# A change to a kernel

A Trainium2 kernel in raw Bass. Each change is traced through the code before it is run; then its result is given, and at the end why.

## The inputs

The reference program's inputs, by name, type and shape:

~~~text
x: float32 [1, 2048, 256]
ctx_768: float32 [1, 1601, 192]
mask_BxS2_bf1: bool [1, 1601]
L0_xattn_g_norm: float32 [256]
L0_xattn_null_kv: float32 [2, 64]
L0_xattn_Wq: float32 [256, 1024]
L0_xattn_Wkv: float32 [192, 2048]
L0_xattn_Wout: float32 [1024, 256]
L0_xattn_g_out: float32 [256]
L0_ffn_k0: bool [512, 1024]
L0_ffn_k1: bool [1024, 1024]
L0_ffn_k2: bool [1024, 256]
L0_ffn_s0: float32 []
L0_ffn_s1: float32 []
L0_ffn_s2: float32 []
~~~

## The kernel

This version passes the check below. Parts that the changes do not touch are left out, as marked.

~~~python
from contextlib import ExitStack
from itertools import islice
import concourse.bass as bass
from concourse import mybir
F32 = mybir.dt.float32
F32R = mybir.dt.float32r
U8 = mybir.dt.uint8
ALU = mybir.AluOpType
ACT = mybir.ActivationFunctionType
AX = mybir.AxisListType
P = 128
SEQ, DIM = 2048, 256
CTX, CDIM = 1601, 192
HEADS, HD = 16, 64
INNER = HEADS * HD
PAIRS = HEADS // 2
QT = SEQ // P
QB, QW = 4, 512
DC = DIM // P
KEYS = CTX + 1
KT = (KEYS + P - 1) // P
KPAD = KT * P
NULL_TILE, NULL_ROW = CTX // P, CTX % P
CAUG = CDIM + 2
C1 = CAUG - P
KCH = KPAD // 4
# ... lines 27 to 31 left out
SW = QW // 2
FF = 1024
# ... lines 34 to 45 left out
CT_N = (KT + 1) // 2
# ... lines 47 to 49 left out
V_CUT = 6 * P
PARTS = {0: [("T1", 0), ("T3", 0)], 1: [("W", 0)], 2: [("W", 1)], 3: [("T1", 1), ("T3", 1)]}
K_AT, Q_AT, MX_AT, L_AT, C_AT = (4, 5, 6, 10), (11, 14, 18, 19), (21, 3, 8, 16), (9, 15, 22, 2), (17, 18)
# ... lines 53 to 60 left out
    at = MXJ - 1 if plain else REST_AT[qb]
# ... lines 62 to 91 left out
        for job in jobs:
# ... lines 93 to 95 left out
        if last and c in C_AT:
# ... lines 97 to 102 left out
PLAN_LAST, X_LAST, Y_LAST, _ = plan_pair(False, True)
# ... lines 104 to 113 left out
        for job in (("XT", 2 * c), ("XT", 2 * c + 1), ("Q", c)):
# ... lines 115 to 118 left out
    for job in ahead:
# ... lines 120 to 124 left out
    for job in order:
        if job[0] in ("CT", "XT", "V", "P"):
# ... lines 127 to 155 left out
    return next(y for at in plan for y, job in at["spare"] if job == ("L", dn, qb))
def seeds_until(step):
    k, odd = divmod(step, 2)
    if k < ALL_BY_VECTOR:
        return k + 1, 2 * k + 1 + odd
    return ALL_BY_VECTOR + 2 * (k - ALL_BY_VECTOR) + 1 + odd, 2 * ALL_BY_VECTOR
# ... lines 162 to 172 left out
CHAIN_N = len(ORDER)
def rows(g):
    return slice(HD * g, HD * g + HD)
# ... lines 176 to 181 stand in the diff
    m_dram = nc.dram_tensor("m_scratch", [PAIRS, QB, 2, QW], F32, kind="Internal").ap()
    r_dram = nc.dram_tensor("r_scratch", [PAIRS, QB, 2, QW], F32, kind="Internal").ap()
    with ExitStack() as es:
        def psum(name, shape):
            return es.enter_context(nc.psum_tensor(name, shape, F32))
        def sem(name):
            return es.enter_context(nc.semaphore(name))
        start = (nc.sbuf_base + 63) // 64 * 64
        at = {"": start}
        def sb(name, shape, dt=F32, region=""):
            size = 1
            for n in shape[1:]:
                size *= n
            size = (size * (1 if dt == U8 else 4) + 63) // 64 * 64
            t = nc.alloc_sbuf_tensor_at(name, shape, dt, offset=at[region])
            at[region] += size
            return t
        ident = sb("ident", [P, P])
        ones = sb("ones", [P, HD])
# ... lines 201 to 205 left out
        keybias = sb("keybias", [P, KT])
        gcol = sb("gcol", [P, DC])
# ... lines 208 to 210 left out
        mx = sb("mx", [P, 2, HD])
        rowbuf = [sb(f"rowbuf{r}", [8, P]) for r in range(2)]
        at["shift"] = at[""]
        shift = [sb(f"shift{r}", [P, 2, QW]) for r in range(2)]
# ... lines 215 to 223 stand in the diff
            ql.append(sb(f"ql{u}", [P, SEQ], F32R))
            kh.append(sb(f"kh{u}", [P, KPAD], F32R))
            kl.append(sb(f"kl{u}", [P, KPAD], F32R))
# ... lines 227 to 243 stand in the diff
        wv0 = sb("wv0", [P, INNER], region="head")
        wv1 = sb("wv1", [P, INNER], region="head")
        vsb = [sb(f"vsb{r}", [P, INNER], region="head") for r in range(2)]
        ctxA = sb("ctxA", [P, KT, CAUG], region="head")
        assert at["head"] <= end_early
        xs = sb("xs", [P, QT, DIM], region="head")
        mask8 = sb("mask8", [KT, P], U8, region="head")
        maskf = sb("maskf", [KT, P], region="head")
        grow = sb("grow", [DC, P], region="head")
        m13 = sb("m13", [P, KT], region="head")
        st = sb("st", [P, QT, 6], region="head")
# ... lines 255 to 260 stand in the diff
        k2raw = sb("k2raw", [P, FK, DIM], U8, region="spent")
        gout = sb("gout", [P, DIM], region="spent")
        wo_sb = sb("wo_sb", [P, PAIRS, DIM], region="spent")
        at["sum"] = at["spent"]
        hf = [sb(f"hf{r}", [P, QW], region="spent") for r in range(2)]
        assert at["spent"] <= end_tail0, (at["spent"], end_tail0)
        xres = sb("xres", [P, QT, DIM], region="tail0")
        w0 = sb("w0", [P, DC, FF], F32R, region="tail0")
        w1 = [sb("w1_0", [P, FF], F32R, region="tail0")]
# ... lines 270 to 273 left out
        assert at["tail0"] <= end_spent, (at["tail0"], end_spent)
        at["late"] = end_all
        attn = [sb(f"attn{r}", [P, DIM], region="spent") for r in range(2)]
        assert at["spent"] <= end_tail0, (at["spent"], end_tail0)
        at["odd"] = end_all + (FK - 2) * FF * 4
        w1 += [sb(f"w1_{k}", [P, FF], F32R, region="late") for k in range(1, FK)]
        otb = sb("otb", [P, PAIRS, QW], region="late")
        acc_d = sb("acc_d", [P, 2, QW], region="sum")
# ... lines 282 to 292 stand in the diff
        ylo = sb("ylo", [P, DC, QW], F32R, region="tail1")
        h0hi = sb("h0hi", [P, FK, QW], F32R, region="tail1")
        assert at["tail1"] <= end_early
        h0lo = sb("h0lo", [P, FK, QW], F32R, region="tail1")
        assert at["tail1"] <= end_early + 3 * 2 * QW * 4
# ... lines 298 to 300 left out
        assert at["tail1"] <= end_all, (at["tail1"], end_all)
# ... lines 302 to 314 left out
        ps_tr = ps_c = [ps_s[0][:, g, :] for g in range(2)]
# ... lines 316 to 319 left out
        ld_ctx = [sem(f"ld_ctx{c}") for c in range(3)]
        ld_mask, ld_x, ld_g = sem("ld_mask"), [sem(f"ld_x{c}") for c in range(4)], sem("ld_g")
        ld_wv, ld_null_k = sem("ld_wv"), sem("ld_null_k")
# ... lines 323 to 328 stand in the diff
        null_set = sem("null_set")
        maskf_made, maskT_made, m13_made, keybias_made = sem("maskf_made"), sem("maskT_made"), sem("m13_made"), sem("keybias_made")
        flag_made = sem("flag_made")
        ctx_masked = sem("ctx_masked")
        tr_made, tr_free = sem("tr_made"), sem("tr_free")
# ... lines 334 to 338 left out
        w_loaded = [sem(f"w_loaded{u}") for u in range(2)]
# ... lines 340 to 386 left out
        def y_bank(c, j, pair):
            return ps_o[j % 2] if pair is None else ps_o[spare_bank(c)[0]]
        def slot(u, s):
            return (STEPS * u + s) % RING
        FIRST_PAIR, LAST_PAIR = (0, 0, 0), (PAIRS - 1, (PAIRS - 1) // 2, (PAIRS - 1) % 2)
        def after(pair):
            if pair is None:
# ... lines 394 to 396 left out
        def pair_loop(eng, body):
            body(FIRST_PAIR, PLAN_FIRST, True, False)
            for n in range(1, PAIRS - 1):
                body((n, n // 2, n % 2), PLAN, False, False)
            body(LAST_PAIR, PLAN_LAST, False, True)
        def turns_before(b):
            return 0 if isinstance(b, int) and b == 0 else 8 * b - 4
# ... lines 404 to 413 stand in the diff
            for h in range(2):
                tiles = slice(h * half, (h + 1) * half)
                sp.dma_start(ctxA[:, tiles, 0:CDIM], ctx_in[0, h * half * P:(h + 1) * half * P, :].rearrange("(t p) c -> p t c", p=P)).then_inc(ld_ctx[h], 16)
            sp.wait_ge(clear_ctx, 2)
            sp.dma_start(mask8[0:NULL_TILE, :], mask[0, 0:NULL_TILE * P].rearrange("(t p) -> t p", p=P)).then_inc(ld_mask, 16)
            sp.dma_start(mask8[NULL_TILE:KT, 0:NULL_ROW], mask[:, NULL_TILE * P:CTX]).then_inc(ld_mask, 16)
            sp.dma_start(ctxA[0:NULL_ROW, NULL_TILE, 0:CDIM], ctx_in[0, NULL_TILE * P:CTX, :]).then_inc(ld_ctx[2], 16)
            sp.dma_start(grow[:, :], g_norm.rearrange("(c p) -> c p", p=P)).then_inc(ld_gn, 16)
            def load_x(c):
                sp.dma_start(xs[:, 4 * c:4 * c + 4, :], x[0, c * QW:(c + 1) * QW, :].rearrange("(t p) d -> p t d", p=P)).then_inc(ld_x[c], 16)
# ... lines 424 to 446 stand in the diff
            def store_shift(n, qb):
                b = blocks(n, qb)
                sp.wait_ge(row_made, b + 1)
                sp.dma_start(m_dram[n, qb].rearrange("g (t w) -> (g t) w", w=P), rowbuf[qb % 2][:, :]).then_inc(shift_stored, 16)
            def spread_shift(n, qb):
# ... lines 452 to 457 left out
                sp.dma_start(shift[qb % 2][:, :, :], m_dram[n, qb].unsqueeze(0).broadcast_to([P, 2, QW])).then_inc(shift_set[qb], 16)
# ... lines 459 to 461 left out
            def store_sums(n, qb):
                b = blocks(n, qb)
                sp.wait_ge(s_copied, b + 1)
                for g in range(2):
                    sp.dma_start(s_dram[n, qb, g].rearrange("(h w) -> h w", w=SW), s_sb[g * HD:g * HD + HD:32, :]).then_inc(s_stored, 16)
# ... lines 467 to 474 left out
            def spread_rec(n, qb):
                b = blocks(n, qb)
                sp.wait_ge(r_stored, 16 * (b + 1))
                for g in range(2):
                    sp.dma_start(rb[rows(g), :], r_dram[n, qb, g, :].unsqueeze(0).broadcast_to([HD, QW])).then_inc(r_loaded, 16)
            def store_o(n, qb):
                sp.wait_ge(norm_done, blocks(n, qb) + 1)
                sp.dma_start(o_dram[n, :, qb * QW:(qb + 1) * QW], o_sb[qb % 2][:, :]).then_inc(o_stored[qb % 2], 16)
# ... lines 483 to 488 stand in the diff
                    store_v(job[1] // 2)
                    stores += 1
                    if stores == 1:
                        spread_shift(0, 0)
                elif job[0] == "MX":
# ... lines 494 to 496 left out
            sp.dma_start(vp[0][NULL_ROW:NULL_ROW + 1, NULL_TILE, :].rearrange("a (h d) -> a h d", h=2),
                         null_kv[1:2, :].unsqueeze(1).broadcast_to([1, 2, HD])).then_inc(v_loaded[0], 16)
            for r in range(2):
# ... lines 500 to 505 stand in the diff
                n, half, u = pair
                nn, nhalf, nu = after(pair)
                if not last:
                    sp.wait_ge(q_lo, QB * (n + 1))
                    sp.wait_ge(k_lo, 4 * (n + 1))
                    load_pair_weights(sp, nn, nu)
# ... lines 512 to 514 left out
                if not last:
                    sp.dma_start(vp[nu][:, :, :], v_dram[nn]).then_inc(v_loaded[nu], 16)
# ... lines 517 to 530 left out
                if last:
                    sp.wait_ge(o_stored[0], 16 * (2 * PAIRS - 1))
# ... lines 533 to 539 left out
                if last:
                    sp.wait_ge(y0_var, 2)
                    sp.wait_ge(o_stored[1], 16 * (2 * PAIRS - 1))
# ... lines 543 to 562 left out
            for r in range(2):
                sp.wait_ge(o_stored[r], 16 * 2 * PAIRS)
# ... lines 565 to 573 left out
        def _(gp):
            gp.memset(ctxA[:, NULL_TILE, :], 0.0).then_inc(clear_ctx, 1)
            gp.memset(mask8[:, :], 0).then_inc(clear_ctx, 1)
            gp.memset(ident[:, :], 0.0).then_inc(ident_made, 1)
            gp.wait_ge(ident_made, 1)
            gp.affine_select(out=ident[:, :], in_=ident[:, :], compare_op=ALU.not_equal, fill=1.0, base=0,
                             pattern=[[-1, P]], channel_multiplier=1).then_inc(ident_made, 1)
            gp.memset(ones[:, :], 1.0).then_inc(init, 1)
            gp.wait_ge(init, 1)
# ... lines 583 to 598 stand in the diff
            def add(n, u, qb, k):
                b = blocks(n, qb)
                chain, tiles = adds_of(b)[k]
                sum_to = acc_odd[:, :, :] if chain else acc[qb % 2][:, :, :]
                terms = [prob[:, slot(u, KT * qb + kt), :, :] for kt in tiles]
# ... lines 604 to 612 left out
                gp.tensor_tensor(sum_to, terms[0], terms[1], ALU.add).then_inc(sums_p, 1)
            def normalise_o(n, qb):
# ... lines 615 to 617 left out
                gp.tensor_tensor(o_sb[qb % 2][:, :], o_sb[qb % 2][:, :], rb[:, :], ALU.mult).then_inc(norm_done, 1)
            def root_of_block_0(r):
                gp.wait_ge(y0_var, 2 + r)
                gp.tensor_scalar(y0var[r][:, :], y0mv[r][:, :, 1], EPS, None, ALU.add).then_inc(y0_root, 1)
                gp.tensor_scalar(y0nm[r][:, :], y0mv[r][:, :, 0], -1.0, None, ALU.mult).then_inc(y0_root, 1)
# ... lines 623 to 625 left out
                gp.tensor_tensor(y0nm[r][:, :], y0nm[r][:, :], y0rs[r][:, :], ALU.mult).then_inc(y0_root, 1)
            def body(pair, plan, first, last):
                n, half, u = pair
                for qb in range(QB):
                    adds = adds_of(blocks(n, qb))
                    for k in range(len(adds)):
# ... lines 632 to 635 left out
                        add(n, u, qb, k)
                        if qb == 0 and k == 0 and not first:
                            normalise_o(n - 1, 2)
                    if qb == 0 and not first:
                        normalise_o(n - 1, 3)
# ... lines 641 to 649 stand in the diff
            def root(i, r, n):
                gp.wait_ge(cv_made, n + 1)
                gp.tensor_tensor(cve[i % 2][:, r:r + 1], cmv[i % 2][:, r, 1:2], epscol[:, :], ALU.add).then_inc(cve_made, 1)
# ... lines 653 to 663 left out
        def _(act):
            act.sem_inc(p_made, S_BUFS)
            act.sem_inc(f_free, 3)
            def spare(c, j, job, pair):
                at = y_count(j, pair)
                ps = y_bank(c, j, pair)
                if job[0] in "KQ":
                    nxt, _, nu = after(pair)
                    act.wait_ge(y_job_made, at + 1)
                    if job[0] == "K":
                        cols = slice(job[2] * KCH, (job[2] + 1) * KCH)
                        act.activation(kh[nu][:, cols], ps[:, 0:KCH], ACT.Copy).then_inc(k_hi, 1)
                    else:
                        cols = slice(job[2] * QW, (job[2] + 1) * QW)
                        act.activation(qh[nu][:, cols], ps[:, :], ACT.Copy).then_inc(q_hi, 1)
                elif job[0] == "MX":
# ... lines 680 to 685 left out
                    act.activation(rowbuf[qb % 2][:, :], ps[0:8, 0:P], ACT.Copy, scale=-1.0).then_inc(row_made, 1)
                    act.wait_ge(row_made, b + 1)
                    act.sem_inc(y_job_free, 1)
                else:
# ... lines 690 to 694 left out
                    act.activation(s_sb[:, :], ps[:, 0:SW], ACT.Copy).then_inc(s_copied, 1)
                    act.wait_ge(s_copied, b + 1)
                    act.sem_inc(y_job_free, 1)
            def copy_o(n, qb, first):
# ... lines 699 to 702 left out
                act.activation(o_sb[qb % 2][:, :], ps_o[qb % 2][:, :], ACT.Copy).then_inc(o_copied, 1)
            def evac_v(h):
                kt, half = h // 2, h % 2
                act.wait_ge(vh_made, h + 1)
                if half == 0 and kt >= 2:
                    act.wait_ge(v_stored[kt % 2], 16 * (kt // 2))
                    act.wait_ge(vp0_filled, kt - 1)
                act.activation(vsb[kt % 2][:, half * 512:(half + 1) * 512], ps_v[h % 2],
                               ACT.Copy).then_inc(vh_free, 1)
# ... lines 712 to 717 left out
            def high_part(what, r):
                cols = slice(V_CUT, KPAD) if r else slice(0, V_CUT)
                if what == "W":
                    act.wait_ge(ld_wv, 48)
                    act.activation(whi[r][:, :], (wv1 if r else wv0)[:, :], ACT.Copy).then_inc(v_hi, 1)
                elif what == "T1":
                    act.wait_ge(tr_free, CT_N)
                    act.activation(chi0[:, cols], cT0[:, cols], ACT.Copy).then_inc(v_hi, 1)
                else:
                    act.activation(c1[rows(0), cols], cT1[rows(0), cols], ACT.Copy).then_inc(v_hi, 1)
            act.wait_ge(init, 5)
            act.activation(preload[:, 0:1], epscol[:, :], ACT.Sqrt)
            for n, job in HEAD:
                if job[0] == "CT":
                    i = job[1]
                    tiles = min(2, KT - 2 * i)
                    cols = slice(2 * i * P, (2 * i + tiles) * P)
                    act.wait_ge(tr_made, i + 1)
                    act.activation(cT0[:, cols], ps_tr[i % 2][:, 0:tiles * P], ACT.Copy)
                    act.activation(cT1[:, cols], ps_tr[i % 2][0:C1, 2 * P:(2 + tiles) * P], ACT.Copy).then_inc(tr_free, 1)
                    if i >= CT_N - 2:
                        root()
                elif job[0] == "P":
                    high_part(*job[1:])
                elif job[0] == "XT":
                    t = 2 * job[1]
# ... lines 744 to 757 stand in the diff
                        act.wait_ge(gcol_made, 1)
            def load_ffn_weights(i):
                if i == 0:
                    act.wait_ge(k_lo, 4 * PAIRS)
                    act.wait_ge(q_lo, QB * PAIRS)
                    act.dma_start(k1raw[:, :, :], k1.rearrange("(c p) n -> p c n", p=P)).then_inc(ld_raw, 16)
                elif i == 1:
                    act.dma_start(k0raw[:, :, :], k0.rearrange("(c p) n -> p c n", p=P)).then_inc(ld_raw, 16)
                elif i == 2:
                    act.dma_start(k2raw[:, :, :], k2.rearrange("(c p) n -> p c n", p=P)).then_inc(ld_raw, 16)
                elif i == 3:
                    act.dma_start(wo_sb[:, :, :], wout.rearrange("(c p) n -> p c n", p=P)).then_inc(ld_wo, 16)
                else:
                    act.dma_start(gout[:, :], g_out.unsqueeze(0).broadcast_to([P, DIM])).then_inc(ld_gout, 16)
            def last_sums():
                act.wait_ge(y_job_made, y_count(Y_LAST, LAST_PAIR) + 1)
                act.wait_ge(s_stored, 32 * (QB * PAIRS - 1))
                act.activation(s_sb[:, :], ps_last[:, 0:SW], ACT.Copy).then_inc(s_copied, 1)
            def scale_block_0(r, tiles):
                act.wait_ge(y0_root, 4 * (r + 1))
                for t in tiles:
                    act.activation(y0[:, t, :], (xres if r else y0)[:, t, :], ACT.Identity, bias=y0nm[r][:, t:t + 1],
                                   scale=y0rs[r][:, t:t + 1]).then_inc(y0_scaled, 1)
            def seed(n, c):
                if CYCLES * n + c >= ALL_BY_VECTOR:
                    return
                for s in (2 * c, 2 * c + 1):
                    qb, kt = s // KT, s % KT
# ... lines 786 to 794 left out
                    act.activation(ps_s[s % S_BUFS][:, heads, :], shift[qb % 2][:, heads, :], ACT.Copy).then_inc(seeded_a, 1)
            def body(pair, plan, first, last):
# ... lines 797 to 799 left out
                for c in range(CYCLES):
                    for s in (2 * c, 2 * c + 1):
                        kt = s % KT
# ... lines 803 to 851 left out
            def round_y(b, t):
                act.wait_ge(t_made, turns_before(b) + t + 1)
                act.activation(yhi[:, :, t * P:(t + 1) * P], ps_t[t % 2][:, 0:DIM].rearrange("p (c q) -> p c q", c=DC),
                               ACT.Copy).then_inc(yhi_made, 1)
# ... lines 856 to 858 left out
            def relu(b, j, scale):
# ... lines 860 to 863 left out
                act.activation(hf[j % 2][:, :], ps_f[j % 3], ACT.Relu, scale=scale).then_inc(h_made, 1)
                act.wait_ge(h_made, 16 * b + j + 1)
                act.sem_inc(f_free, 1)
            def tail(b, with_next):
# ... lines 868 to 870 left out
                if start:
                    act.wait_ge(sums_p, sums_until(QB * PAIRS))
                for m in range(8):
                    if start and m in (3, 4):
                        half = slice(4 * (m - 3), 4 * (m - 2))
                        act.activation(w2[:, half, :], k2raw[:, half, :], ACT.Identity, bias=minus_one[:, :], scale=2.0).then_inc(w2_made, 1)
# ... lines 877 to 879 left out
                for m in range(DC):
                    j = 16 + m
                    act.wait_ge(f_made, 18 * b + j + 1)
                    act.activation(fT[m][:, :], ps_f[j % 3], ACT.Copy, scale=s2x8[:, :]).then_inc(fT_made, 1)
                    act.wait_ge(fT_made, DC * b + m + 1)
# ... lines 885 to 892 left out
        def _(dve):
# ... lines 894 to 898 left out
            dve.wait_ge(ld_mask, 32)
            dve.tensor_copy(maskf[:, :], mask8[:, :]).then_inc(maskf_made, 1)
            dve.wait_ge(maskT_made, 1)
# ... lines 902 to 909 stand in the diff
            dve.tensor_copy(gcol[:, :], ps_o[1][:, 0:DC]).then_inc(gcol_made, 1)
            for i in range(CT_N):
                if 2 * i == NULL_TILE:
                    dve.wait_ge(ld_ctx[2], 16)
                elif 2 * i % (NULL_TILE // 2) == 0:
                    dve.wait_ge(ld_ctx[4 * i // NULL_TILE], 16)
                for kt in range(2 * i, min(2 * i + 2, KT)):
                    masked = dve.tensor_scalar(ctxA[:, kt, 0:CDIM], ctxA[:, kt, 0:CDIM], m13[:, kt:kt + 1], None, ALU.mult)
# ... lines 918 to 926 left out
            def normalise(c):
# ... lines 928 to 931 left out
                for t in range(4 * c, 4 * c + 4):
                    dve.tensor_scalar(xs[:, t, :], xs[:, t, :], mv[:, t, 0:1], rs[:, t:t + 1],
                                      ALU.subtract, ALU.mult).then_inc(ln_out, 1)
            def rest_of_keys(c, j, pair):
                nxt, _, nu = after(pair)
                cols = slice(c * KCH, (c + 1) * KCH)
                ps = y_bank(K_AT[c], j, pair)
                dve.wait_ge(k_hi, 4 * nxt + c + 1)
                dve.tensor_tensor(kl[nu][:, cols], ps[:, 0:KCH], kh[nu][:, cols].bitcast(F32), ALU.subtract).then_inc(k_lo, 1)
                dve.wait_ge(k_lo, 4 * nxt + c + 1)
                dve.sem_inc(y_job_free, 1)
            def rest_of_queries(c, j, pair):
                nxt, _, nu = after(pair)
                cols = slice(c * QW, (c + 1) * QW)
                ps = y_bank(Q_AT[c], j, pair)
                dve.wait_ge(q_hi, QB * nxt + c + 1)
                dve.tensor_tensor(ql[nu][:, cols], ps[:, :], qh[nu][:, cols].bitcast(F32), ALU.subtract).then_inc(q_lo, 1)
                dve.wait_ge(q_lo, QB * nxt + c + 1)
                dve.sem_inc(y_job_free, 1)
            def maxima(j, job, pair, ps, halves=None):
                dn, qb, i, k = job
                at = x_count(j, pair)
                if k == 0 and pair is not None or qb:
                    dve.wait_ge(mx_made, blocks(0 if pair is None else pair[0] + dn, qb))
                dve.wait_ge(x_made, at + 1)
                if halves is not None:
                    g, h = halves
                    dve.reduce_max(mxh[:, g, i // MXF, i % MXF:i % MXF + 1], ps[:, g, 0:MXW], AX.X).then_inc(x_half_free, 1)
                    dve.reduce_max(mxh[:, h, i // MXF, i % MXF:i % MXF + 1], ps[:, h, 0:MXW], AX.X).then_inc(x_free, 1)
                elif i < MXJ - 1:
                    dve.reduce_max(mxh[:, :, i // MXF, i % MXF], ps[:, :, 0:MXW], AX.X).then_inc(x_free, 1)
                else:
                    dve.reduce_max(mxh[:, :, :, MXF], ps[:, :, 0:4 * MXR].rearrange("p g (t k) -> p g t k", k=MXR), AX.X).then_inc(x_free, 1)
                if k == MXJ - 1:
                    dve.wait_ge(x_free, at + 1)
                    if pair is None:
                        dve.wait_ge(init, 6)
# ... lines 969 to 975 left out
            def normalise_late(qb):
# ... lines 977 to 980 left out
                dve.tensor_tensor(o_sb[qb % 2][:, :], o_sb[qb % 2][:, :], rb[:, :], ALU.mult).then_inc(norm_done, 1)
# ... lines 982 to 988 left out
            def statistics_of_block_0(i, j):
                at = x_count(j, LAST_PAIR)
                dve.wait_ge(x_made, at + 1)
                dve.wait_ge(pv_done, RING + STEPS * (PAIRS - 1))
# ... lines 993 to 997 left out
                for t in range(2 * i, 2 * i + 2):
                    got = dve.bn_aggr(y0mv[0][:, t, :], y0st[:, t, :])
# ... lines 1000 to 1005 stand in the diff
                cols = slice(V_CUT, KPAD) if r else slice(0, V_CUT)
                if what == "W":
                    dve.tensor_tensor(wlo[r][:, :], (wv1 if r else wv0)[:, :], whi[r][:, :].bitcast(F32), ALU.subtract).then_inc(v_lo, 1)
                elif what == "T1":
                    dve.tensor_tensor(clo0[:, cols], cT0[:, cols], chi0[:, cols].bitcast(F32), ALU.subtract).then_inc(v_lo, 1)
                else:
                    dve.tensor_tensor(c1[rows(1), cols], cT1[rows(0), cols], c1[rows(0), cols].bitcast(F32), ALU.subtract).then_inc(v_lo, 1)
# ... lines 1013 to 1015 left out
            for j, job in HEAD:
                if job[0] == "K":
                    rest_of_keys(job[1], j, None)
                    if job[1] == 3:
                        statistics(2)
                        statistics(3)
                        for c in range(1, 4):
# ... lines 1023 to 1028 stand in the diff
                    maxima(j, job[1:], None, head_x(j))
            def attn_block_0(part):
                if part == 0:
# ... lines 1032 to 1034 left out
                    dve.tensor_tensor(y0[:, :, :], y0[:, :, :], gout[:, :].unsqueeze(1).broadcast_to([P, 4, DIM]), ALU.mult).then_inc(y0_step, 1)
                    return
                half = slice(2 * part - 2, 2 * part)
                dve.wait_ge(y0_step, 5)
                dve.tensor_tensor(xres[:, half, :], xres[:, half, :], y0[:, half, :], ALU.add).then_inc(y0_step, 1)
# ... lines 1040 to 1047 left out
            def split_small_weights(q):
                if q == 0:
                    dve.wait_ge(ld_raw, 48)
                    dve.wait_ge(ld_g, 48)
                    dve.wait_ge(pv_done, RING + STEPS * (PAIRS - 1))
                    dve.tensor_scalar(s2x8[:, :], scol[:, 2:3], 8.0, None, ALU.mult).then_inc(s2_made, 1)
                cols = slice(q * DIM, (q + 1) * DIM)
                dve.tensor_tensor(w0[:, :, cols], k0raw[:, 0:DC, cols], k0raw[:, DC:2 * DC, cols], ALU.subtract).then_inc(w0_made, 1)
            def seed(n, c):
                alone = CYCLES * n + c >= ALL_BY_VECTOR
                for s in (2 * c, 2 * c + 1) if alone else (2 * c,):
                    qb, kt = s // KT, s % KT
# ... lines 1060 to 1187 left out
        def _(pe):
# ... lines 1189 to 1194 left out
            def project_v(h, part):
                kt, half = h // 2, h % 2
                keys, cols = slice(kt * P, (kt + 1) * P), slice(half * 512, (half + 1) * 512)
# ... lines 1198 to 1207 left out
                else:
                    pe.matmul(ps_v[h % 2], c1[:, keys], whi[1][:, cols], start=False, stop=False)
                    pe.matmul(ps_v[h % 2], c1[:, keys], wlo[1][:, cols], start=False, stop=True).then_inc(vh_made, 1)
# ... lines 1211 to 1238 left out
            def spare(c, j, job, pair, plan=None):
                at = y_count(j, pair)
                ps = y_bank(c, j, pair)
                if pair is None:
# ... lines 1243 to 1245 left out
                    elif job[0] == "MX":
                        pe.wait_ge(y_job_free, at)
                    elif at >= 2:
                        pe.wait_ge(y_job_free, at - 1)
                else:
                    pe.wait_ge(y_job_free, at)
                    if plan[c]["third"] is not None:
# ... lines 1253 to 1256 left out
                if job[0] == "K":
                    nxt, nhalf, nu = after(pair)
                    i = job[2]
# ... lines 1260 to 1280 stand in the diff
                    n = 0 if pair is None else pair[0] + dn
                    pe.wait_ge(mx_made, blocks(n, qb) + 1)
                    if pair is None:
                        pe.wait_ge(init, 6)
                    pe.matmul(ps[0:HD, 0:P], mx[:, qb % 2, :], ident[:, :], start=True, stop=True).then_inc(y_job_made, 1)
                else:
                    _, dn, qb = job
                    sums(ps, pair[0] + dn, qb)
            def sums(ps, n, qb):
                b = blocks(n, qb)
                terms = [prob[:, slot(n % 2, KT * qb + kt), :, :] for kt in BY_TENSOR.get(b, ())] + [acc[qb % 2]]
                for i, term in enumerate(terms):
                    if i == len(terms) - 1:
                        pe.wait_ge(sums_p, sums_until(b + 1))
                    for q in range(4):
                        cols = slice(q % 2 * SW, (q % 2 + 1) * SW)
                        last = pe.matmul(ps[quarter(q), 0:SW], ones[:, 0:32], term[:, q // 2, cols], start=(i == 0), stop=(i == len(terms) - 1))
                last.then_inc(y_job_made, 1)
            for n, job in HEAD:
                if job[0] == "CT":
# ... lines 1301 to 1304 left out
                    if i >= 2:
                        pe.wait_ge(tr_free, i - 1)
# ... lines 1307 to 1310 left out
                    if i == CT_N - 1:
                        pe.wait_ge(tr_free, CT_N)
                elif job[0] == "XT":
# ... lines 1314 to 1317 left out
                    pe.wait_ge(tr_free, i - 1)
# ... lines 1319 to 1327 left out
                elif job[0] == "SA":
                    if n == HEAD_BESIDE_Q + 1:
                        pe.wait_ge(tr_free, CT_N + XT_N)
# ... lines 1331 to 1337 left out
            def scores(n, u, s):
                qb, kt = s // KT, s % KT
# ... lines 1340 to 1348 left out
            def values(n, u, s, plan, pair):
                qb, kt = s // KT, s % KT
# ... lines 1351 to 1359 left out
            def last_sums(u):
# ... lines 1361 to 1364 left out
                for i, term in enumerate(terms):
                    for q in range(4):
                        cols = slice(q % 2 * SW, (q % 2 + 1) * SW)
# ... lines 1368 to 1505 left out
~~~

## The check

Each version is built for the chip and then run in the instruction-level simulator with its race detector on. The run must end, and the outputs must be finite and agree with the reference within bounds. A version can fail by a data race, a semaphore race, a deadlock, NaN or inf, wrong values, a read of memory that it has not written, or a refusal by the build. The simulator fills memory that was never written with NaN and refuses most reads of bytes that still belong to an earlier tile. The race detector takes semaphore waits and drains, with what follows from them, as order. Queue order serves between TensorE's matmuls and transposes, except in the row-tile case below; on another engine it does not order a compute instruction's write after an earlier compute instruction's read, whatever the distance. It also counts as data races, when nothing orders them, two engines on one PSUM bank and 32-partition quadrant, reads included; two matmuls from different row tiles of one tiling mode into one bank and quadrant; and two Pool instructions in which different Q7 cores both read or both write the same 16 partitions, the cores being counted from each operand's start partition. A wait on an engine's compute instruction covers its earlier compute instructions. Most reads of SBUF or PSUM bytes last written under another tensor's name are refused, padding included.

## Change 1, to the kernel above

~~~diff
--- before.py
+++ after.py
@@ -176,6 +176,8 @@
 def quarter(q):
     return slice(32 * q, 32 * q + 32)
 def xattn_ffn_kernel(nc, x, ctx_in, mask, g_norm, null_kv, wq, wkv, wout, g_out, k0, k1, k2, s0, s1, s2, out):
+    wh_dram = nc.dram_tensor("wh_scratch", [PAIRS, P, 4, P], F32, kind="Internal").ap()
+    wl_dram = nc.dram_tensor("wl_scratch", [PAIRS, P, 4, P], F32, kind="Internal").ap()
     v_dram = nc.dram_tensor("v_scratch", [PAIRS, P, KT, P], F32, kind="Internal").ap()
     o_dram = nc.dram_tensor("o_scratch", [PAIRS, P, SEQ], F32, kind="Internal").ap()
     s_dram = nc.dram_tensor("s_scratch", [PAIRS, QB, 2, QW], F32, kind="Internal").ap()
@@ -215,9 +217,11 @@
         s8, r8 = sb("s8", [P, 8]), sb("r8", [P, 8])
         s_sb, rb = sb("s_sb", [P, SW]), sb("rb", [P, QW])
         o_sb = [sb(f"o_sb{r}", [P, QW]) for r in range(2)]
-        wqp = sb("wqp", [P, DC, P])
-        wkp0 = [sb(f"wkp0_{u}", [P, P]) for u in range(2)]
-        wkp1 = [sb(f"wkp1_{u}", [C1, P]) for u in range(2)]
+        wkp0 = sb("wkp0", [P, P])
+        wkp1 = sb("wkp1", [C1, P])
+        whp = sb("whp", [P, 4, P], F32R)
+        wlp = sb("wlp", [P, 3, P], F32R)
+        wln = sb("wln", [C1, P], F32R)
         qh, ql, kh, kl = [], [], [], []
         def operands(u):
             qh.append(sb(f"qh{u}", [P, SEQ], F32R))
@@ -227,17 +231,21 @@
         at["tail0"] = at[""]
         operands(0)
         at["spent"] = at["raw"] = end_spent = at[""]
-        xT = sb("xT", [P, DC, SEQ])
+        xlo = sb("xlo", [P, DC, SEQ], F32R)
         cT0 = sb("cT0", [P, KPAD])
+        at["c1n"] = at[""]
         cT1 = sb("cT1", [C1, KPAD])
+        c1n = sb("c1n", [C1, KPAD], F32R, region="c1n")
         end_tail0 = at["tail1"] = at["head"] = at[""]
         operands(1)
         end_early = at[""]
         prob = sb("prob", [P, RING, 2, QW])
         end_head = at[""]
+        at["wlo0"] = at[""]
         vp1 = sb("vp1", [P, KT, P])
         at["vp0"] = at[""]
         vp = [sb("vp0", [P, KT, P]), vp1]
+        at["whi"] = at[""]
         acc = [sb(f"acc{r}", [P, 2, QW]) for r in range(2)]
         end_all = at[""]
         assert end_all <= nc.sbuf_usable_end, end_all
@@ -255,6 +263,11 @@
         mv = sb("mv", [P, QT, 2], region="head")
         sd = sb("sd", [P, QT], region="head")
         rs = sb("rs", [P, QT], region="head")
+        null_ind = sb("null_ind", [P, KT], region="head")
+        nk, nkl = sb("nk", [1, P], region="head"), sb("nkl", [1, P], F32R, region="head")
+        at["wrest"] = at["head"]
+        wraw = sb("wraw", [P, 4, INNER], region="head")
+        wrest = sb("wrest", [P, 4, INNER], F32R, region="wrest")
         assert at["head"] <= end_head
         k0raw = sb("k0raw", [P, 2 * DC, FF], U8, region="spent")
         k1raw = sb("k1raw", [P, FK, FF], U8, region="spent")
@@ -282,11 +295,15 @@
         fT = [sb(f"fT{m}", [P, QW], region="shift") for m in range(DC)]
         at["parts"] = end_all
         chi0, clo0, c1 = [sb(name, [P, KPAD], F32R, region="parts") for name in ("chi0", "clo0", "c1")]
+        wst = [sb(f"wst{r}", [P, 4, P], F32R, region="parts") for r in range(2)]
+        nkh = sb("nkh", [1, P], F32R, region="parts")
         assert at["parts"] <= at["odd"]
-        at["parts"] = at["odd"] + FF * 4
-        whi = [sb(f"whi{r}", [P, INNER], F32R, region="parts") for r in range(2)]
-        wlo = [sb(f"wlo{r}", [P, INNER], F32R, region="parts") for r in range(2)]
-        assert at["parts"] <= at["late"]
+        at["xhi"] = at["odd"] + FF * 4
+        xhi = sb("xhi", [P, DC, SEQ], F32R, region="xhi")
+        assert at["xhi"] <= at["late"]
+        at["wlo1"] = at["odd"]
+        whi = [sb(f"whi{r}", [P, INNER], F32R, region="whi") for r in range(2)]
+        wlo = [sb(f"wlo{r}", [P, INNER], F32R, region=f"wlo{r}") for r in range(2)]
         acc_odd = sb("acc_odd", [P, 2, QW], region="odd")
         assert at["late"] <= nc.sbuf_usable_end, (at["late"], nc.sbuf_usable_end)
         yhi = sb("yhi", [P, DC, QW], F32R, region="tail1")
@@ -323,6 +340,9 @@
         init = sem("init")
         v_hi, v_lo, v_null, v_rest = sem("v_hi"), sem("v_lo"), sem("v_null"), sem("v_rest")
         vp0_filled = sem("vp0_filled")
+        ld_wraw, w_split, x_hi, c1n_made = sem("ld_wraw"), sem("w_split"), sem("x_hi"), sem("c1n_made")
+        w_stored = [sem(f"w_stored{r}") for r in range(2)]
+        ld_nk, nk_split, ld_nulls = sem("ld_nk"), sem("nk_split"), sem("ld_nulls")
         ld_gn, gT_made, gcol_made = sem("ld_gn"), sem("gT_made"), sem("gcol_made")
         ident_made = sem("ident_made")
         clear_ctx = sem("clear_ctx")
@@ -404,10 +424,9 @@
         def blocks(n, qb):
             return QB * n + qb
         def load_pair_weights(eng, n, u):
-            c = n * P
-            eng.dma_start(wqp[:, :, :], wq[:, bass.ds(c, P)].rearrange("(c p) n -> p c n", p=P)).then_inc(w_loaded[u], 16)
-            eng.dma_start(wkp0[u][:, :], wkv[0:P, bass.ds(c, P)]).then_inc(w_loaded[u], 16)
-            eng.dma_start(wkp1[u][0:CDIM - P, :], wkv[P:CDIM, bass.ds(c, P)]).then_inc(w_loaded[u], 16)
+            eng.dma_start(whp[:, :, :].bitcast(F32), wh_dram[n]).then_inc(w_loaded[u], 16)
+            eng.dma_start(wlp[:, :, :].bitcast(F32), wl_dram[n, :, 0:3, :]).then_inc(w_loaded[u], 16)
+            eng.dma_start(wln[0:CDIM - P, :].bitcast(F32), wl_dram[n, 0:CDIM - P, 3, :]).then_inc(w_loaded[u], 16)
         @block.sync
         def _(sp):
             half = NULL_TILE // 2
@@ -424,23 +443,35 @@
             load_x(0)
             sp.wait_ge(init, 4)
             row = CDIM - P
-            for u in range(2):
-                sp.dma_start(wkp1[u][row:row + 1, :].rearrange("a (h d) -> a h d", h=2),
-                             null_kv[0:1, :].unsqueeze(1).broadcast_to([1, 2, HD])).then_inc(ld_null_k, 16)
-            load_pair_weights(sp, 0, 0)
+            sp.dma_start(wkp1[row:row + 1, :].rearrange("a (h d) -> a h d", h=2),
+                         null_kv[0:1, :].unsqueeze(1).broadcast_to([1, 2, HD])).then_inc(ld_null_k, 16)
+            sp.dma_start(wkp0[:, :], wkv[0:P, 0:P]).then_inc(w_loaded[0], 16)
+            sp.dma_start(wkp1[0:CDIM - P, :], wkv[P:CDIM, 0:P]).then_inc(w_loaded[0], 16)
+            sp.dma_start(wraw[:, 0:DC, :], wq[:, :].rearrange("(c p) n -> p c n", p=P)).then_inc(w_loaded[0], 16)
             load_x(1)
             sp.dma_start(wv0[:, :], wkv[0:P, INNER:2 * INNER]).then_inc(ld_wv, 16)
             for r in range(2):
                 sp.dma_start(wv1[rows(r), :], wkv[P:CDIM, INNER:2 * INNER]).then_inc(ld_wv, 16)
             load_x(2)
             load_x(3)
+            sp.dma_start(wraw[:, 2, :], wkv[0:P, 0:INNER]).then_inc(ld_wraw, 16)
+            for r in range(2):
+                sp.dma_start(wraw[rows(r), 3, :], wkv[P:CDIM, 0:INNER]).then_inc(ld_wraw, 16)
+            sp.dma_start(nk[:, :].rearrange("a (h d) -> a h d", h=2),
+                         null_kv[0:1, :].unsqueeze(1).broadcast_to([1, 2, HD])).then_inc(ld_nk, 16)
             for c, s in enumerate((s0, s1, s2)):
                 sp.dma_start(scol[:, c:c + 1], s.unsqueeze(0).broadcast_to([P, 1])).then_inc(ld_g, 16)
+            def store_weights(n):
+                sp.wait_ge(w_split, 2 * n + 2)
+                sp.dma_start(wh_dram[n], wst[n % 2][:, :, :].bitcast(F32)).then_inc(w_stored[n % 2], 16)
+                sp.dma_start(wl_dram[n], wrest[:, :, n * P:(n + 1) * P].bitcast(F32)).then_inc(w_stored[n % 2], 16)
             def store_v(kt):
                 sp.wait_ge(vh_free, 2 * (kt + 1))
                 keys = slice(0, NULL_ROW if kt == NULL_TILE else P)
                 sp.dma_start(v_dram[:, keys, kt, :].rearrange("r p d -> p r d"),
                              vsb[kt % 2][keys, :].rearrange("p (r d) -> p r d", d=P)).then_inc(v_stored[kt % 2], 16)
+                if kt < PAIRS - 1:
+                    store_weights(kt + 1)
                 if kt == NULL_TILE:
                     sp.dma_start(v_dram[:, NULL_ROW + 1:P, kt, :].rearrange("r p d -> p r d"),
                                  vsb[kt % 2][NULL_ROW + 1:P, :].rearrange("p (r d) -> p r d", d=P)).then_inc(v_rest, 16)
@@ -483,6 +514,9 @@
             for g in range(2):
                 sp.dma_start(v_dram[:, NULL_ROW, NULL_TILE, rows(g)],
                              null_kv[1:2, :].broadcast_to([PAIRS, HD])).then_inc(v_null, 16)
+            sp.wait_ge(nk_split, 2)
+            sp.dma_start(wln[row:row + 1, :].bitcast(F32), nkh[:, :].bitcast(F32)).then_inc(ld_nulls, 16)
+            sp.dma_start(wln[row + 1:row + 2, :].bitcast(F32), nkl[:, :].bitcast(F32)).then_inc(ld_nulls, 16)
             stores = 1
             for _, job in HEAD:
                 if job[0] == "V" and job[1] % 2 and job[2]:
@@ -500,6 +534,8 @@
                 sp.wait_ge(v_stored[r], 16 * ((KT + 1 - r) // 2))
             sp.wait_ge(v_rest, 16)
             sp.wait_ge(v_null, 32)
+            for r in range(2):
+                sp.wait_ge(w_stored[r], 32 * ((PAIRS - 1 + r) // 2))
             def load_ot(b):
                 sp.dma_start(otb[:, :, :], o_dram[:, :, bass.ds(b * QW, QW)].rearrange("k p q -> p k q")).then_inc(ot_loaded, 16)
             def body(pair, plan, first, last):
@@ -583,16 +619,15 @@
             gp.wait_ge(ident_made, 2)
             gp.wait_ge(clear_ctx, 2)
             gp.sem_inc(init, 1)
-            for u in range(2):
-                gp.memset(wkp1[u][CDIM - P:C1, :], 0.0).then_inc(init, 1)
+            gp.memset(wkp1[CDIM - P:C1, :], 0.0).then_inc(init, 2)
             gp.wait_ge(init, 4)
             gp.memset(epscol[:, :], EPS)
             gp.memset(minus_one[:, :], -1.0)
             gp.memset(minus_half[:, :], -0.5)
             gp.memset(eps2col[:, :], EPS * EPS).then_inc(init, 1)
-            gp.memset(ctxA[:, 0:NULL_TILE, CDIM + 1:CAUG], 0.0).then_inc(null_set, 1)
-            gp.wait_ge(clear_ctx, 1)
-            gp.affine_select(out=ctxA[:, NULL_TILE, CDIM + 1:CAUG], in_=ctxA[:, NULL_TILE, CDIM + 1:CAUG],
+            gp.memset(null_ind[:, :], 0.0).then_inc(null_set, 1)
+            gp.wait_ge(null_set, 1)
+            gp.affine_select(out=null_ind[:, NULL_TILE:KT], in_=null_ind[:, NULL_TILE:KT],
                              compare_op=ALU.not_equal, fill=1.0, base=-NULL_ROW, pattern=[[0, 1]],
                              channel_multiplier=1).then_inc(null_set, 1)
             gp.memset(mx[:, :, :], 0.0).then_inc(init, 1)
@@ -641,9 +676,31 @@
                     if qb:
                         if qb < 3:
                             normalise_o(n, qb - 1)
+            def split_weights(n):
+                cols = slice(n * P, (n + 1) * P)
+                if n == 0:
+                    gp.wait_ge(w_loaded[0], 48)
+                    gp.tensor_copy(whp[:, 0:DC, :], wraw[:, 0:DC, cols]).then_inc(w_split, 1)
+                    gp.wait_ge(w_split, 1)
+                    gp.tensor_tensor(wlp[:, 0:DC, :], wraw[:, 0:DC, cols], whp[:, 0:DC, :].bitcast(F32), ALU.subtract).then_inc(w_split, 1)
+                    return
+                if n == 1:
+                    gp.wait_ge(ld_wraw, 48)
+                if n >= 3:
+                    gp.wait_ge(w_stored[n % 2], 32 * ((n - 1) // 2))
+                gp.tensor_copy(wst[n % 2][:, :, :], wraw[:, :, cols]).then_inc(w_split, 1)
+                gp.wait_ge(w_split, 2 * n + 1)
+                gp.tensor_tensor(wrest[:, :, cols], wraw[:, :, cols], wst[n % 2][:, :, :].bitcast(F32), ALU.subtract).then_inc(w_split, 1)
             gp.sem_inc(sums_p, 1)
             gp.wait_ge(init, 6)
+            split_weights(0)
+            gp.wait_ge(ld_nk, 16)
+            gp.tensor_copy(nkh[:, :], nk[:, :]).then_inc(nk_split, 1)
+            gp.wait_ge(nk_split, 1)
+            gp.tensor_tensor(nkl[:, :], nk[:, :], nkh[:, :].bitcast(F32), ALU.subtract).then_inc(nk_split, 1)
             for kt in range(KT):
+                if kt < PAIRS - 1:
+                    split_weights(kt + 1)
                 gp.wait_ge(vh_free, 2 * kt + 1)
                 gp.tensor_copy(vp[0][:, kt, :], vsb[kt % 2][:, 0:P]).then_inc(vp0_filled, 1)
             pair_loop(gp, body)
@@ -744,14 +801,16 @@
                     i = CT_N + job[1]
                     act.wait_ge(tr_made, i + 1)
                     for c in range(DC):
-                        copied = act.activation(xT[:, c, t * P:(t + 2) * P], ps_tr[i % 2][:, c * 2 * P:(c + 1) * 2 * P],
-                                                ACT.Copy, scale=gcol[:, c:c + 1])
-                    copied.then_inc(tr_free, 1)
+                        act.activation(xhi[:, c, t * P:(t + 2) * P], ps_tr[i % 2][:, c * 2 * P:(c + 1) * 2 * P],
+                                       ACT.Copy, scale=gcol[:, c:c + 1]).then_inc(x_hi, 1)
                 elif job[0] == "V":
                     if job[2]:
                         evac_v(job[1])
                         if job[1] in (2, 4):
                             root()
+                        if job[1] == 6:
+                            act.wait_ge(v_lo, 6)
+                            act.activation(c1n[:, :], cT1[:, :], ACT.Copy).then_inc(c1n_made, 1)
                 elif job[0] != "SA":
                     spare(0, n, ("MX", 0, 0) if job[0] == "MX" else (job[0], 0, job[1]), None)
                     if job == ("K", 3):
@@ -902,8 +961,9 @@
             dve.tensor_copy(m13[:, :], ps_o[0][:, 0:KT]).then_inc(m13_made, 1)
             dve.wait_ge(m13_made, 1)
             dve.wait_ge(null_set, 2)
+            dve.tensor_scalar(ctxA[:, :, CDIM + 1], m13[:, :], -1.0, 1.0, ALU.mult, ALU.add)
             dve.tensor_scalar(ctxA[:, :, CDIM], m13[:, :], -1.0, 1.0, ALU.mult, ALU.add).then_inc(flag_made, 1)
-            dve.tensor_tensor(keybias[:, :], m13[:, :], ctxA[:, :, CDIM + 1], ALU.add).then_inc(keybias_made, 1)
+            dve.tensor_tensor(keybias[:, :], m13[:, :], null_ind[:, :], ALU.add).then_inc(keybias_made, 1)
             dve.wait_ge(keybias_made, 1)
             dve.tensor_scalar(keybias[:, :], keybias[:, :], -1.0, -MASKED, ALU.add, ALU.mult).then_inc(keybias_made, 1)
             dve.wait_ge(gT_made, 1)
@@ -1000,6 +1060,13 @@
                 got.then_inc(y0_var, 1)
                 dve.wait_ge(y0_step, 2 * i + 2)
                 dve.sem_inc(x_free, 1)
+            def rest_of_x(k):
+                cols = slice(2 * k * P, 2 * (k + 1) * P)
+                dve.wait_ge(x_hi, DC * (k + 1))
+                for c in range(DC):
+                    rest = dve.scalar_tensor_tensor(xlo[:, c, cols], ps_tr[(CT_N + k) % 2][:, c * 2 * P:(c + 1) * 2 * P], gcol[:, c:c + 1],
+                                                    xhi[:, c, cols].bitcast(F32), ALU.mult, ALU.subtract)
+                rest.then_inc(tr_free, 1)
             low_parts = iter(range(1, 7))
             def low_part(what, r):
                 dve.wait_ge(v_hi, next(low_parts))
@@ -1023,6 +1090,8 @@
                             normalise(c)
                 elif job[0] == "P":
                     low_part(*job[1:])
+                elif job[0] == "XT":
+                    rest_of_x(job[1])
                 elif job[0] == "Q":
                     rest_of_queries(job[1], j, None)
                 elif job[0] == "SA":
@@ -1260,21 +1329,33 @@
                     if i == 0:
                         pe.wait_ge(w_loaded[nu], 48 * (nhalf + 1))
                         if pair is None:
-                            pe.wait_ge(ld_null_k, 32)
+                            pe.wait_ge(ld_null_k, 16)
                     cols = slice(i * KCH, (i + 1) * KCH)
-                    for g in range(2):
-                        pe.matmul(ps[rows(g), 0:KCH], wkp0[nu][:, rows(g)], cT0[:, cols], start=True, stop=False)
-                    for g in range(2):
-                        last = pe.matmul(ps[rows(g), 0:KCH], wkp1[nu][:, rows(g)], cT1[:, cols], start=False, stop=True)
+                    if pair is None:
+                        for g in range(2):
+                            pe.matmul(ps[rows(g), 0:KCH], wkp0[:, rows(g)], cT0[:, cols], start=True, stop=False)
+                        for g in range(2):
+                            last = pe.matmul(ps[rows(g), 0:KCH], wkp1[:, rows(g)], cT1[:, cols], start=False, stop=True)
+                    else:
+                        if i == 0:
+                            pe.wait_ge(c1n_made, 1)
+                            pe.wait_ge(ld_nulls, 32)
+                        pe.matmul(ps[:, 0:KCH], whp[:, 2, :], chi0[:, cols], start=True, stop=False)
+                        pe.matmul(ps[:, 0:KCH], whp[:, 2, :], clo0[:, cols], start=False, stop=False)
+                        pe.matmul(ps[:, 0:KCH], wlp[:, 2, :], chi0[:, cols], start=False, stop=False)
+                        pe.matmul(ps[:, 0:KCH], whp[:, 3, :], c1[:, cols], start=False, stop=False)
+                        last = pe.matmul(ps[:, 0:KCH], wln[:, :], c1n[:, cols], start=False, stop=True)
                     last.then_inc(y_job_made, 1)
                 elif job[0] == "Q":
                     i = job[2]
                     if pair is None:
+                        pe.wait_ge(w_split, 2)
                         pe.wait_ge(tr_free, CT_N + 2 * i + 2)
                     cols = slice(i * QW, (i + 1) * QW)
                     for k in range(DC):
-                        for g in range(2):
-                            last = pe.matmul(ps[rows(g), :], wqp[:, k, rows(g)], xT[:, k, cols], start=(k == 0), stop=(k == DC - 1))
+                        pe.matmul(ps[:, :], whp[:, k, :], xhi[:, k, cols], start=(k == 0), stop=False)
+                        pe.matmul(ps[:, :], whp[:, k, :], xlo[:, k, cols], start=False, stop=False)
+                        last = pe.matmul(ps[:, :], wlp[:, k, :], xhi[:, k, cols], start=False, stop=(k == DC - 1))
                     last.then_inc(y_job_made, 1)
                 elif job[0] == "MX":
                     _, dn, qb = job
~~~

### Trace

1. Hunks in order.
- DRAM scratch `wh_dram`, `wl_dram`, [8,128,4,128] fp32.
- `wqp` and the per-`u` `wkp0`/`wkp1` give way to single `wkp0`, `wkp1` and F32R `whp`, `wlp`, `wln`.
- `xT` becomes `xlo`; `c1n` aliases `cT1`; `wlo0` sits on `vp1`, `whi` on `acc`.
- Head region gains `null_ind`, `nk`, `nkl`, `wraw`; `wrest` aliases `wraw`.
- `parts` gains `wst`, `nkh`; `xhi` takes the old `whi` place; `wlo1` sits on `acc_odd`.
- Nine new semaphores.
- `load_pair_weights` reads the scratch.
- SP: new loads, `store_weights`, null rows of `wln`, waits on `w_stored`.
- Pool: one `wkp1` memset with increment 2, `null_ind`, `split_weights`, the `nk` split.
- ACT: writes `xhi`, increments `x_hi` instead of `tr_free`; copies `cT1` to `c1n`.
- DVE: column 193 of `ctxA`, `rest_of_x` increments `tr_free`.
- PE: five K matmuls for later pairs, three Q matmuls per chunk.

2. Space. Constants: KT=13, KPAD=1664, C1=66, NULL_TILE=12, NULL_ROW=65. Persistent region: removed 1024+1024+1024=3072 bytes; added 512+512+2048+1536+512=5120, so 2 KiB more. `parts`: 3×6656+2×2048+512=24576 against `(FK - 2) * FF * 4`; `w2[:, 4:8]` points to FK=8, giving 24576, which meets `<=`. `xhi` is 16384 bytes, the size of the old four `whi`/`wlo`. `whi` is 2×4096 on `acc` of 2×4096; `wlo0` is 4096 on `vp1` of 6656. The head region grows by about 17.5 KiB; RING is left out, so that total cannot be formed.

3. Counts. `init`: the memset now gives 2 at once, so values 4, 5, 6 fall as before. `w_loaded[0]`: three DMAs reach 48 for pair 0; pair 1 gives `w_loaded[1]`=48, pair 2 gives `w_loaded[0]`=96=48×(1+1). `ld_null_k` has one DMA and waits for 16. `ld_wraw` has 1+2 DMAs and waits for 48. `tr_free` still gains one per XT job, now from DVE after `wait_ge(x_hi, DC * (k + 1))`, which also keeps ACT and DVE apart on the `ps_tr` bank. `w_split`: after split n the value is 2n+2, as `store_weights` waits.

4. `w_stored`. n=1 gives [1]=32, n=2 [0]=32, n=3 [1]=64, through n=7 [1]=128. Can a partial count meet a wait? `split_weights(3)` waits [1]≥32 while only n=1's two DMAs exist, because store 3 needs `w_split`≥8. n=7 waits 96, from n=1,3,5. The final waits are 32×(7//2)=96 and 32×(8//2)=128, both full totals, placed before any `load_pair_weights` read of the scratch.

5. Deadlock in the head? Pool at kt=0 runs split(1), then waits `vh_free`≥1. At kt=2, split(3) needs store_weights(1), which follows `store_v(0)` and `vh_free`≥2. ACT's `evac_v(4)` needs `vp0_filled`≥1, which came at Pool's kt=0. At kt=6, split(7) needs store_weights(5) after `store_v(4)`, `vh_free`≥10; `evac_v(8)` needs `vp0_filled`≥3, already given. SP's `nk_split` wait depends on loads that SP issued earlier. The printed lines form no cycle.

6. `whp`/`wlp` reuse. The reload for pair n+1 waits `q_lo`≥4(n+1) and `k_lo`≥4(n+1). Those follow `q_hi`/`k_hi`, which follow `y_job_made` on the last matmul of each job, so all readers are finished. Slots 2 and 3 are unwritten for pair 0, whose K path uses `wkp0`/`wkp1` only. `wln` rows 0:64 come from the reload and rows 64, 65 from the two `ld_nulls` DMAs, waited at 32.

7. Values of K. `c1` holds hi in rows 0:64 and lo in 64:128; `whp[:, 3, :]` holds the same 64 weight rows twice, giving Whi·(hi+lo). `wln`·`c1n` adds Wlo·c and the null rows. Columns 192 and 193 are both 1−m13, weighted by `nkh` and `nkl`, summing to the null key as row 64 did before. For pair 0, `wkp1` row 65 is zero. `keybias` takes `null_ind`, written under `null_set`=2. The removed `wait_ge(clear_ctx, 1)` is covered by the earlier Pool wait on `clear_ctx`≥2, which precedes `null_set`.

8. `c1n` over `cT1`. ACT writes after `v_lo`≥6, which closes DVE's reads of `cT1`. Is PE's pair-0 read of `cT1` finished? It is if the K jobs precede V job 6 in `HEAD`, through ACT's `y_job_made` wait; the order is left out. `statistics(2)` at K 3 and `root()` at V 2, 4 fit that order. PE reads `c1n` after `c1n_made`. `cT1` is not read under its own name afterwards in the printed lines.

9. `whi`, `wlo` aliases. `vp[1]` is loaded after `v_stored` is full, which follows all `vh_free` and so all `project_v` matmuls. Pool's first `acc` write follows `vh_free`≥25 only, the copy of h=24; h=25 still reads `whi[1]` (`acc[1]`) and `wlo[1]` (`acc_odd`). The `add` must wait for `prob`, made from score matmuls later in PE order; those waits are in left-out lines. The Trainium skill, "PSUM — Partial Sum Buffer", states that matmuls start and complete in program order, which would close it.

10. `wrest` over `wraw`. Split n writes only columns n×128 to (n+1)×128 and later splits read other columns, so no byte is read under the wrong name. Split 0 leaves `wraw` unchanged. The in-place subtract waits for the copy. The store reads `wrest`, all four slots written.

11. Pool neighbours and cores. All split operands start at partition 0, so each core keeps its own partitions. The `vp[0]` copy beside them touches other buffers. `wst[n % 2]` is rewritten after the store that read it, which followed `w_split`=2n+2 and so the subtract.

12. Legality. `rest_of_x` takes one PSUM tensor, an SBUF tensor and an SBUF pointer, all from partition 0; the same PSUM page allows at most one PSUM tensor input. ACT waits `gcol_made` after K 3 and DVE wrote `gcol` itself; DVE's `x_hi` wait inherits ACT's wait, provided K 3 precedes the XT jobs. The SP DMAs bitcast their F32R sides to F32; the Trainium skill, "DMA: Bandwidth & Descriptors", states that a float32r destination casts, and the bitcast removes it. Whether the builder accepts a DMA-written buffer read as F32R by a matmul, or Pool writing F32R, the Trainium skill does not say. The values stored are already rounded.

13. Late aliases. `xhi` lies at `w1[7]` onward into `otb`, where `whi`/`wlo` lay, but it now lives until the last Q job. `chi0`, `clo0`, `c1` likewise live until the last K job under `w1[1..6]`. `k1raw` loads after `k_lo`≥32 and `q_lo`≥32, so `w1` writers follow. The `load_ot` call site is left out; the wait before it near `o_stored[0]`≥240 lies in the last pair, after all Q jobs.

14. Weighing. No printed line shows a fault. Open points, in order: the head-space assert and F32R acceptance at build, then the order of `c1n` against pair 0's K jobs, then `acc` over `whi`. The riskiest new access is the matmul read of the single `whp`, closed by `sp.wait_ge(q_lo, ...)`, `sp.wait_ge(k_lo, ...)` and `pe.wait_ge(w_loaded[nu], ...)`. The version is expected to pass.

Verdict before the run: it passes the check (chance of passing: 62 in 100).

### Result

The version passed the check. It also gave the right result on a Trainium2 chip.

## Why change 1 passed

A near version failed with a semaphore race:

~~~text
SemaphoreRace: Pool (I-964) waits for semaphore $119 w_stored >= 32, which can be met by SP (I-214) (incremented it to 16), SP (I-215) (incremented it to 32) and also by SP (I-219) (incremented it to 48), SP (I-220) (incremented it to 64): on hardware the wait may pass after either.
~~~

From that version to this one:

~~~diff
--- before.py
+++ after.py
@@ -341,5 +341,6 @@
         v_hi, v_lo, v_null, v_rest = sem("v_hi"), sem("v_lo"), sem("v_null"), sem("v_rest")
         vp0_filled = sem("vp0_filled")
-        ld_wraw, w_split, w_stored, x_hi, c1n_made = sem("ld_wraw"), sem("w_split"), sem("w_stored"), sem("x_hi"), sem("c1n_made")
+        ld_wraw, w_split, x_hi, c1n_made = sem("ld_wraw"), sem("w_split"), sem("x_hi"), sem("c1n_made")
+        w_stored = [sem(f"w_stored{r}") for r in range(2)]
         ld_nk, nk_split, ld_nulls = sem("ld_nk"), sem("nk_split"), sem("ld_nulls")
         ld_gn, gT_made, gcol_made = sem("ld_gn"), sem("gT_made"), sem("gcol_made")
@@ -463,6 +464,6 @@
             def store_weights(n):
                 sp.wait_ge(w_split, 2 * n + 2)
-                sp.dma_start(wh_dram[n], wst[n % 2][:, :, :].bitcast(F32)).then_inc(w_stored, 16)
-                sp.dma_start(wl_dram[n], wrest[:, :, n * P:(n + 1) * P].bitcast(F32)).then_inc(w_stored, 16)
+                sp.dma_start(wh_dram[n], wst[n % 2][:, :, :].bitcast(F32)).then_inc(w_stored[n % 2], 16)
+                sp.dma_start(wl_dram[n], wrest[:, :, n * P:(n + 1) * P].bitcast(F32)).then_inc(w_stored[n % 2], 16)
             def store_v(kt):
                 sp.wait_ge(vh_free, 2 * (kt + 1))
@@ -534,5 +535,6 @@
             sp.wait_ge(v_rest, 16)
             sp.wait_ge(v_null, 32)
-            sp.wait_ge(w_stored, 32 * (PAIRS - 1))
+            for r in range(2):
+                sp.wait_ge(w_stored[r], 32 * ((PAIRS - 1 + r) // 2))
             def load_ot(b):
                 sp.dma_start(otb[:, :, :], o_dram[:, :, bass.ds(b * QW, QW)].rearrange("k p q -> p k q")).then_inc(ot_loaded, 16)
@@ -686,5 +688,5 @@
                     gp.wait_ge(ld_wraw, 48)
                 if n >= 3:
-                    gp.wait_ge(w_stored, 32 * (n - 2))
+                    gp.wait_ge(w_stored[n % 2], 32 * ((n - 1) // 2))
                 gp.tensor_copy(wst[n % 2][:, :, :], wraw[:, :, cols]).then_inc(w_split, 1)
                 gp.wait_ge(w_split, 2 * n + 1)
@@ -1061,6 +1063,6 @@
             def rest_of_x(k):
                 cols = slice(2 * k * P, 2 * (k + 1) * P)
+                dve.wait_ge(x_hi, DC * (k + 1))
                 for c in range(DC):
-                    dve.wait_ge(x_hi, DC * k + c + 1)
                     rest = dve.scalar_tensor_tensor(xlo[:, c, cols], ps_tr[(CT_N + k) % 2][:, c * 2 * P:(c + 1) * 2 * P], gcol[:, c:c + 1],
                                                     xhi[:, c, cols].bitcast(F32), ALU.mult, ALU.subtract)
~~~

The weakest place is the double buffer `wst`. Pool's `split_weights(n)` rewrites `wst[n % 2]`, which SP's `store_weights(n - 2)` reads by DMA. The line that holds it is `gp.wait_ge(w_stored[n % 2], 32 * ((n - 1) // 2))`, with one semaphore per slot. For n=3 it waits for `w_stored[1]` ≥ 32. Only store 1's two DMAs can feed that count, because store 3 waits for `w_split` ≥ 8, which split 3 itself produces.

The near version had a single `w_stored` and waited `32 * (n - 2)`, also 32 at n=3. Store 2 needs only `w_split` ≥ 6, so it can be in flight while Pool waits. The message names this: Pool I-964's wait can be met by SP I-214 and I-215, which bring the count to 16 and 32 and so are store 1, and also by I-219 and I-220, which bring it to 48 and 64 and so are store 2.

The rule comes from the Trainium skill, "DMA: Bandwidth & Descriptors", and agrees with the message: up to 16 engines each add to a DMA's semaphore as they finish, so with two DMAs in flight on one semaphore the later one's increments can fill the count before the earlier one is complete. Pool could then overwrite `wst[1]` while store 1 still reads it; that corruption is not run. The last lines of the diff, the `x_hi` wait of `rest_of_x`, are a separate matter that the message does not name: waiting per `c` let DVE read the `ps_tr` bank for `c` = 0 while ACT could still read it for `c` = 1. The final waits, 96 and 128, are full totals for stores 2, 4, 6 and 1, 3, 5, 7.

The trace in hindsight. Step 4 decided it: it asked whether a partial count could meet the `w_stored` wait and closed it with store 3's need for `w_split` ≥ 8; step 11 tied that wait to the `wst` rewrite. Step 1's "Nine new semaphores" holds: 4 + 2 + 3. Step 13 misplaces tiles: `xhi` starts at `at["odd"] + FF * 4`, which is past `w1[7]`, and lies on `otb` alone, while `chi0`, `clo0` and `c1` (19968 bytes) end inside `w1[5]`, and `w1[6]` lies under `wst` and `nkh`. In step 2 the growth of the head region is 64 + 512 + 512 + 16384 = 17472 bytes, about 17.1 KiB, not 17.5. Neither slip touches the verdict. Steps 2 (FK=8, RING), 8 (order of `HEAD`), 9 (waits of `add`), 12 (K 3 before XT) and 13 (`load_ot` call site) rested on left-out lines or inference. The pass settles the space asserts, the builder's acceptance of the F32R uses, and, for the race detector, the `c1n` and `acc`/`whi` orders.

To carry over. When a change adds a double-buffered staging tile that DMAs drain, check at each reuse wait whether a DMA from the other slot can be in flight on the same semaphore. The wait is sound only if every DMA able to increment it by then is one the wait needs complete, or one whose increments are ordered after those that the wait counts.
